# A change to a kernel

A Trainium2 kernel in raw Bass. Each change is traced through the code before it is run; then its result is given, and at the end why.

## The inputs

From the reference program:

~~~python
kernel_name = 'mk_perceiver_d1_seqx_r2_ac9f15'
~~~

The reference program's inputs, by name, type and shape:

~~~text
x: float32 [1, 256, 2048]
ctx_4096: float32 [1, 25088, 2048]
L0_attn_Wq: float32 [2048, 64, 32]
L0_attn_bq: float32 [64, 32]
L0_attn_Wk: float32 [2048, 64, 8]
L0_attn_bk: float32 [64, 8]
L0_attn_Wv: float32 [2048, 64, 8]
L0_attn_bv: float32 [64, 8]
L0_ffn_W_base: float32 [2048, 2048]
L0_ffn_b_base: float32 [2048]
L0_ffn_W_gate: float32 [8, 2048]
L0_ffn_A: float32 [8, 16, 2048]
L0_ffn_B: float32 [8, 2048, 16]
~~~

## The kernel

This version passes the check below. Parts that the changes do not touch are left out, as marked.

~~~python
from contextlib import ExitStack
import concourse.bass as bass
from concourse import mybir
F32 = mybir.dt.float32
U32 = mybir.dt.uint32
ALU = mybir.AluOpType
ACT = mybir.ActivationFunctionType
AX = mybir.AxisListType
F32R = mybir.dt.float32r
BF16 = mybir.dt.bfloat16
P = 128
BANK = 512
# ... lines 13 to 20 left out
SCORE_BANK = 2
MID_BANK = 4
OUT_BANK = 6
def perceiver_block(nc, x, ctx, wq, bq, wk, bk, wv, bv, w_base, b_base, w_gate, lora_a, lora_b, out):
    _, TOK, DIM = x.shape
    KEYS = ctx.shape[1]
    DH, HEADS = bq.shape
    KVH = bk.shape[1]
    REP = HEADS // KVH
    EXPERTS, RANK, _ = lora_a.shape
    OUTF = w_base.shape[0]
    TT = TOK // P
    DC = DIM // P
    KB = 512
    KT = KB // P
    NB = KEYS // KB
    PIECES = 4
    QKC = DH * KVH
    ER = EXPERTS * RANK
    AG = ER + EXPERTS
# ... lines 41 to 43 left out
    SQ = 32
    QR = P // SQ
    QF = DIM // QR
    RG = KB // SQ
    HALF = QF // 2
    CH = DC // 2
# ... lines 50 to 53 left out
    assert TT == 2 and QKC == BANK and ER == P and NB * KB == KEYS and NB % 2 == 1 and DIM == PIECES * BANK
    X_GROUPS = TT * DC // 4
    G_X0 = 0
    G_PT = G_X0 + X_GROUPS
    G_X1 = G_PT + TT * NB
# ... lines 59 to 69 left out
    PC = QKC // P
    BASE_W = FB * DC
# ... lines 72 to 80 left out
    def dve_splits(w):
        return DC * NB + sum(not by_pool(k) for k in range(w + 1))
    def pool_splits(w):
        return sum(by_pool(k) for k in range(w + 1))
    with ExitStack() as stack:
        def sem(name):
            return stack.enter_context(nc.semaphore(name))
# ... lines 88 to 93 left out
        def put(at, name, shape, dt=F32):
            return nc.alloc_sbuf_tensor_at(name, shape, dt, offset=at)
# ... lines 96 to 100 left out
        KIB = 1024
# ... lines 102 to 107 left out
        raw = put(at_raw, "raw", [P, 2, KT, BANK])
        quart = put(at_quart, "quart", [P, 2, RG, HALF])
        quart0 = put(at_lo, "quart0", [P, 2, RG, HALF])
        nat_hi = put(at_hi, "nat_hi", [P, PIECES, KT, BANK], F32R)
        nat_lo = put(at_lo, "nat_lo", [P, PIECES, KT, BANK], F32R)
# ... lines 113 to 116 left out
        probs = put(at_probs, "probs", [P, TT, KB])
        pt_hi = put(at_probs + 4 * KIB, "pt_hi", [P, TT, KT, P], F32R)
        pt_lo = put(at_probs + 8 * KIB, "pt_lo", [P, TT, KT, P], F32R)
        wq_in = put(at_probs + 12 * KIB, "wq_in", [P, DIM])
        wq_out = put(at_probs + 20 * KIB, "wq_out", [P, QKC])
        win = put(at_probs + 12 * KIB, "win", [P, P // SQ, DIM // QR])
        stage = put(at_probs + 20 * KIB, "stage", [P, 4 * P])
        stage2 = put(at_probs + 12 * KIB, "stage2", [P, 4 * P])
# ... lines 125 to 130 stand in the diff
        acc = put(at_acc, "acc", [P, TT, DIM])
        more_hi = put(at_acc, "more_hi", [P, RING_CH, KB], F32R)
        more_lo = put(at_acc + 8 * KIB, "more_lo", [P, RING_CH, KB], F32R)
        xt_hi = sb("xt_hi", [P, DC, TOK], F32R)
        xt_lo = sb("xt_lo", [P, DC, TOK], F32R)
# ... lines 136 to 138 left out
        iota8 = sb("iota8", [P, EXPERTS])
# ... lines 140 to 143 left out
        w_rows = (put(at_quart + 24 * KIB, "w_rows0", [P, KT, BANK]), put(at_probs + 12 * KIB, "w_rows1", [P, KT, BANK]),
                  put(at_raw, "w_rows2", [P, KT, BANK]), put(at_raw + 8 * KIB, "w_rows3", [P, KT, BANK]))
# ... lines 146 to 200 left out
        gate_e = late("gate_e", [P, TT, EXPERTS])
        gate_s = late("gate_s", [P, TT])
        gate_r = late("gate_r", [P, TT])
        gate_p = late("gate_p", [P, TT, EXPERTS])
# ... lines 205 to 209 left out
        pick = late("pick", [P, TT, 2, EXPERTS])
        route = late("route", [P, TT, EXPERTS])
# ... lines 212 to 222 left out
        lg = late("lg", [P, TT, EXPERTS])
# ... lines 224 to 226 left out
        ps = stack.enter_context(nc.psum_tensor("ps", [P, 8, BANK], F32))
# ... lines 228 to 231 left out
        wt_dram = nc.dram_tensor("wt_dram", (DC, P, OUTF), F32)
        wp_dram = nc.dram_tensor("wp_dram", (PC, P, OUTF), F32)
# ... lines 234 to 244 left out
        group_done = sem("group_done")
        hi_drained = sem("hi_drained")
        lo_drained = sem("lo_drained")
# ... lines 248 to 255 left out
        dve_step = sem("dve_step")
        var_ready = sem("var_ready")
        std_ready = sem("std_ready")
        xhat_ready = sem("xhat_ready")
        scores_ready = sem("scores_ready")
# ... lines 261 to 266 stand in the diff
        out_ready = sem("out_ready")
        acc_updated = sem("acc_updated")
        x_again = sem("x_again")
        win_loaded = sem("win_loaded")
        win_turned = sem("win_turned")
        win_half = sem("win_half")
        win_summed = sem("win_summed")
        wt_stored = [sem(f"wt_stored{k}") for k in range(5)]
# ... lines 275 to 317 left out
        wk_rows = wk.rearrange("(a c i) d h -> a i c (d h)", a=QR, i=SQ)
        wv_rows = wv.rearrange("(a c i) d h -> a i c (d h)", a=QR, i=SQ)
        wq_rows = wq_dram.rearrange("(a c i) n -> a i c n", a=QR, i=SQ)
# ... lines 321 to 323 left out
            return (more_lo if w >= MORE_W and w // RING_CH % 2 else ch_lo)[:, w % RING_CH, :]
        class Turn:
            def __init__(self, i, step, off=0):
                self.i, self.step, self.off, self.parity = i, step, off, (1 + step) % 2
                self.first = isinstance(i, int) and i < 0
# ... lines 329 to 334 stand in the diff
                return self.i * (2 * n) + n * (2 * self.off + 1 + self.step) + plus
        def x0_part(part, k):
            return part[:, k // TT * 4:k // TT * 4 + 4, k % TT * P:(k % TT + 1) * P]
        def piece_of(v, by_tiles):
            return (v % PIECES, v // PIECES) if by_tiles else (v // TT, v % TT)
        def out_bank(v, by_tiles):
            return END_BANKS[v] if by_tiles else OUT_BANK + v % 2
        FIRST = Turn(-1, 1)
        START = (Turn(0, 0), Turn(0, 1))
        PAIRS = (NB - 3) // 2
        WQ_PAIRS = DC // 2
# ... lines 346 to 352 stand in the diff
            with eng.Fori(1, WQ_PAIRS) as i:
                for step in range(2):
                    work(Turn(i, step))
        def in_w_pairs(eng, work):
            with eng.Fori(0, PAIRS - WQ_PAIRS) as m:
                for step in range(2):
                    work(Turn(m, step, WQ_PAIRS), m)
        block = stack.enter_context(nc.Block())
        @block.sync
        def _(sp):
            def load_rows(j, src):
                sp.dma_start(raw[:, j % 2], src).then_inc(raw_loaded[j], 16)
            def ctx_rows(row0, j):
                return ctx[0, bass.ds(row0, KB), j * BANK:(j + 1) * BANK].rearrange("(t p) d -> p t d", p=P)
            def load_quarters(h, src, to=quart, done=quart_loaded):
                for a in range(QR):
                    sp.dma_start(to[a * SQ:(a + 1) * SQ, h], src(a)).then_inc(done[h], 16)
            def ctx_quarter(row0, h):
                return lambda a: ctx[0, bass.ds(row0, KB), a * QF + h * HALF:a * QF + (h + 1) * HALF].rearrange(
                    "(r j) x -> j r x", j=SQ)
            def load_in_chunks(to, src, a, done):
                sp.dma_start(to.rearrange("p (c a i) -> p a c i", a=QR, i=SQ)[:, a],
                             src[:, a * QF:(a + 1) * QF].rearrange("p (c i) -> p c i", i=SQ)).then_inc(done, 16)
# ... lines 376 to 382 stand in the diff
                if k < 4:
                    to, of = wt_dram[4 * k:4 * k + 4, :, bass.ds(m * P, P)], stages[k % 2]
                else:
                    to, of = wp_dram[:, :, bass.ds(m * P, P)], stage2
                sp.dma_start(to.rearrange("c p o -> p c o"), of[:].rearrange("p (c o) -> p c o", c=4)).then_inc(wt_stored[k], 16)
# ... lines 388 to 395 left out
                load_rows(j, ctx_rows(0, j))
            load_quarters(1, ctx_quarter(KB, 1))
            for j in range(2):
                sp.wait_ge(nat_ready[j], 1)
                load_rows(j + 2, ctx_rows(0, j + 2))
# ... lines 401 to 410 stand in the diff
                    sp.wait_ge(nat_ready[j + 2], turn.times(1))
                    load_rows(j, ctx_rows(turn.times(KB), j))
                if step == 0:
                    store_turned(m, 0)
                next_quarters(turn, 1, quarter(turn.times(KB, KB), 1))
# ... lines 416 to 454 stand in the diff
                sp.dma_start(side_rows[0:1, col * QKC:(col + 1) * QKC],
                             b_.rearrange("(a d) h -> a (d h)", a=1)).then_inc(bias_loaded, 16)
            load_w_rows(0, wk_rows)
            sp.wait_ge(nat_ready[0], NB)
            load_rows(2, ctx_rows(last_row0, 2))
            store_turned(LAST_M, 4)
            sp.wait_ge(nat_ready[1], NB)
            load_rows(3, ctx_rows(last_row0, 3))
            for k in range(5):
                sp.wait_ge(wt_stored[k], 16 * (LAST_M + 1))
            load_w_rows(1, wk_rows)
            for j in range(2, PIECES):
                sp.wait_ge(nat_ready[j], NB)
# ... lines 468 to 470 left out
            for a in range(QR):
                load_in_chunks(side_rows[64:64 + EXPERTS, :], w_gate, a, gate_loaded)
            for n, rows in ((1, wq_rows), (2, wv_rows)):
                for j in range(PIECES):
                    sp.wait_ge(nat_ready[j], NB + n)
                    load_w_rows(j, rows)
            def store_qk(n, w, of):
                for t in range(TT):
                    sp.wait_ge(qk_split, TT * n + t + 1)
                    for at, slots in STACK_RUNS[w]:
                        sp.dma_start(qk_dram[w, t, at:at + slots.stop - slots.start].rearrange("s g m d -> m (s g) d"),
                                     of[:, t, slots].rearrange("p s (g d) -> p (s g) d", d=DH)).then_inc(qk_stored, 16)
            def heads_back(w, to):
                sp.wait_ge(qk_stored, 3 * TT * (2 - w) * 16)
                for m in range(0, P, SLICE):
                    for t in range(TT):
                        at = P // TT * t
                        sp.dma_start(to[at:at + STACK, m:m + SLICE],
                                     qk_dram[w, t, :, :, m:m + SLICE].rearrange("s g m d -> (s g) m d")).then_inc(qk_back, 16)
            store_qk(0, 1, k_nat)
            sp.wait_ge(nat_ready[0], NB + 3)
            for a in range(QR):
                load_in_chunks(a_nat[:], lora_a.rearrange("e r d -> (e r) d"), a, a_loaded)
            sp.wait_ge(nat_ready[1], NB + 3)
            heads_back(1, k_t)
            store_qk(1, 0, q_nat)
            for j in range(2, PIECES):
                sp.wait_ge(nat_ready[j], NB + 3)
# ... lines 499 to 507 left out
        def _(pool):
            pool.memset(ident[:, :], 0.0).then_inc(consts_set, 1)
            pool.memset(ones[:, :], 1.0).then_inc(consts_set, 1)
            pool.iota(iota8[:, :], [[1, EXPERTS]], base=0, channel_multiplier=0,
# ... lines 512 to 520 left out
            def lo_piece(j, ready):
                pool.wait_ge(nat_hi_ready, ready)
                for t in range(KT):
                    last = pool.tensor_tensor(nat_lo[:, j, t], raw[:, j % 2, t], nat_hi[:, j, t].bitcast(F32), ALU.subtract)
                last.then_inc(nat_ready[j], 1)
            def split_block(turn, pieces=range(PIECES)):
                for j in pieces:
                    lo_piece(j, turn.times(PIECES, j + 1))
# ... lines 529 to 531 left out
            with pool.Fori(0, WQ_PAIRS) as i:
                for step in range(2):
                    pool.dma_start(wq_in[:], wq[bass.ds(i * (2 * P) + step * P, P)].rearrange("p d h -> p (d h)")
                                   ).then_inc(wq_loaded, 16)
                    split_block(Turn(i, step), range(2))
                    pool.wait_ge(wq_loaded, i * 32 + 16 * step + 16)
                    pool.tensor_tensor(w4[:, :, 0], w4[:, :, 0], w4[:, :, 1], ALU.add).then_inc(wq_half, 1)
                    pool.tensor_tensor(w4[:, :, 2], w4[:, :, 2], w4[:, :, 3], ALU.add).then_inc(wq_half, 1)
                    pool.wait_ge(wq_half, i * 4 + 2 * step + 2)
                    pool.tensor_tensor(wq_out[:], w4[:, :, 0], w4[:, :, 2], ALU.add).then_inc(wq_summed, 1)
                    pool.wait_ge(wq_summed, i * 2 + step + 1)
                    pool.dma_start(wq_dram[bass.ds(i * (2 * P) + step * P, P)], wq_out[:]).then_inc(wq_stored, 16)
                    pool.wait_ge(wq_stored, i * 32 + 16 * step + 16)
                    split_block(Turn(i, step), range(2, PIECES))
            win4 = win[:].rearrange("p r (n j) -> p (r n) j", j=REP)
            def sum_win(m):
# ... lines 548 to 551 left out
                pool.wait_ge(wt_stored[2], m * 16 + 16)
                pool.tensor_tensor(stage[:], win4[:, :, 0], win4[:, :, 2], ALU.add).then_inc(win_summed, 1)
            def w_pair(turn, m):
                if turn.step == 1:
# ... lines 556 to 558 left out
            for turn in REST:
                w_pair(turn, LAST_M)
            for j in (0, 2):
                pool.wait_ge(nat_hi_ready, NB * PIECES + j + 1)
                for t in range(KT):
                    last = pool.tensor_tensor(nat_lo[:, j, t], w_rows[j][:, t], nat_hi[:, j, t].bitcast(F32), ALU.subtract)
                last.then_inc(nat_ready[j], 1)
            def load_base(w):
                if w < BASE_W:
                    of = wt_dram[w % DC, :, w // DC * KB:(w // DC + 1) * KB]
                else:
                    of = wp_dram[w % PC, :, (w - BASE_W) // PC * KB:((w - BASE_W) // PC + 1) * KB]
                if w < RING_TR:
                    pool.wait_ge(chunk_split, DC * NB - RING_TR + w + 1)
                elif by_pool(w - RING_TR):
# ... lines 574 to 576 left out
                pool.dma_start(tr[:, w % RING_TR, :], of).then_inc(base_loaded[w % RING_TR], 16)
            def lo_base(w):
                pool.wait_ge(chunk_hi, DC * NB + w + 1)
# ... lines 580 to 584 left out
            pool.wait_ge(lo_drained, G_A)
            def sums(src, out, rows, before):
                quads = src[rows].rearrange("p (n j) -> p n j", j=REP)
                first, second = half_sum[0][rows], half_sum[1][rows]
                pool.tensor_tensor(first, quads[:, :, 0], quads[:, :, 1], ALU.add).then_inc(a_summed, 1)
                pool.tensor_tensor(second, quads[:, :, 2], quads[:, :, 3], ALU.add).then_inc(a_summed, 1)
                pool.wait_ge(a_summed, before + 2)
                for c in range(PC):
                    cols = slice(c * P, (c + 1) * P)
                    to = out[rows, cols].rearrange("p (a b g) -> p b a g", a=QR, b=PC)
                    pool.tensor_tensor(to, first[:, cols].rearrange("p (b a g) -> p b a g", a=QR, b=PC),
                                       second[:, cols].rearrange("p (b a g) -> p b a g", a=QR, b=PC),
                                       ALU.add).then_inc(a_summed, 1)
                pool.wait_ge(a_summed, before + 2 + PC)
            pool.wait_ge(gate_loaded, 16 * QR)
            sums(side_rows, gate_sum, slice(64, 64 + EXPERTS), 0)
            pool.wait_ge(a_loaded, 16 * QR)
# ... lines 602 to 611 left out
            def add_bias(piece):
                t, cols = piece // FB, slice(piece % FB * KB, (piece % FB + 1) * KB)
                if piece == 0:
                    pool.wait_ge(bias_loaded, 4 * 16)
                    pool.wait_ge(group_done, G_GSUM + 1)
# ... lines 617 to 624 left out
        def _(act):
            def bank4(bank):
                return ps[:, bank, :].rearrange("p (a m) -> p a m", a=4)
            def hi_group(g, bank, dst, src):
                act.wait_ge(group_done, g + 1)
                act.copy(dst, src).then_inc(hi_drained, 1)
            def plain_group(h, dst):
                act.wait_ge(plain_done, h + 1)
                act.copy(dst, bank4(PLAIN_BANK + h % 2)).then_inc(plain_drained, 1)
            def hi_x_tile(g0, tile):
                for k in range(tile * X_GROUPS // TT, (tile + 1) * X_GROUPS // TT):
                    hi_group(g0 + k, X1_BANKS[k], xt_hi[:, (k % 4) * 4:(k % 4) * 4 + 4, (k // 4) * P:(k // 4 + 1) * P],
                             bank4(X1_BANKS[k]))
# ... lines 638 to 645 left out
            def hi_piece(j, loads, free, users):
                act.wait_ge(raw_loaded[j], loads)
                if users is not None:
                    act.wait_ge(users, free)
                act.copy(nat_hi[:, j], raw[:, j % 2]).then_inc(nat_hi_ready, 1)
# ... lines 651 to 670 stand in the diff
                    hi_chunk(turn.times(DC, c), c)
                    if c == LEAD and not turn.first:
                        for q in range(TT):
                            softmax(turn, q)
                    if c == (7 if turn.second else 5) and not turn.first:
                        for q in range(TT):
                            probs_group(turn, q)
                    if c in late:
                        late_row_piece(turn, late[c])
                    rows = FIRST_ROWS if turn.first else SECOND_ROWS if turn.second else ROWS
# ... lines 681 to 685 left out
            act.activation(early_exp[:, 0:1], ones[:, 0:1], ACT.Exp)
            for k in range(X_GROUPS):
                hi_group(G_X0 + k, X0_BANKS[k % X_RING], x0_part(xt_hi, k), bank4(X0_BANKS[k % X_RING]))
# ... lines 689 to 695 left out
            for turn in REST:
                iteration(turn)
            end = Turn(NB // 2, 0)
# ... lines 699 to 701 left out
            probs_group(end, 0)
            late_row_piece(end, 3)
            probs_group(end, 1)
# ... lines 705 to 708 left out
            def wk_piece(j):
                w_piece(0, j, out_ready, 8 * (NB - 1) + PIECES + j + 1)
# ... lines 711 to 723 left out
            def first_parts(n, to):
                for t in range(TT):
                    act.wait_ge(qkv_done, n * TT + t + 1)
                    act.copy(to[:, t, PART_SLOTS[n][0]].rearrange("p (g d) -> p g d", g=KVH),
                             ps[:, QKV_BANKS[n] + t, :].rearrange("p (d g) -> p g d", g=KVH)).then_inc(qk_part1, 1)
            def second_parts(n, to):
                for t in range(TT):
                    act.wait_ge(qk_rested, n * TT + t + 1)
                    act.copy(to[:, t, PART_SLOTS[n][1]], qk_rest[:, t]).then_inc(qk_part2, 1)
            def hi_base(w):
                act.wait_ge(base_loaded[w % RING_TR], 16 * (w // RING_TR + 1))
                act.wait_ge(chunk_used, DC * NB + users_before(w))
# ... lines 736 to 739 left out
            def keep_base(ob):
                act.wait_ge(base_first, ob + 1)
                if ob == 0:
                    act.wait_ge(qk_stored, 12 * 16)
                    act.wait_ge(group_done, G_GSUM + 1)
                act.activation(base_x[:, 0, ob * KB:(ob + 1) * KB], ps[:, 0, :], ACT.Copy,
# ... lines 746 to 759 left out
            src = ps[:, QKV_BANKS[2], :].rearrange("p (d g) -> p g d", g=KVH)
            act.copy(v_dup[:, 0, :, 0, :], src).then_inc(v_copied[0], 1)
            act.copy(v_dup[:, 0, :, 1, :], src).then_inc(v_copied[0], 1)
            def v_group(k):
                t, half = k // 2, k % 2
                act.wait_ge(plain_done, H_V + k + 1)
                for j in range(2):
                    rows, col = slice(DH * j, DH * (j + 1)), (KVH + 1) * j + 4 * half
                    tokens = bank4(PLAIN_BANK + k % 2)[rows].rearrange("p g (m j) -> p g m j", j=2)[:, :, :, j]
# ... lines 769 to 771 left out
            def exponent(o):
                act.wait_ge(att_shifted, o + 1)
                act.activation(att_e[:, o % 2, :], att_e[:, o % 2, :], ACT.Exp, scale=SCALE).then_inc(att_exped, 1)
            for w in range(RING_CH, PRE_W + RING_CH):
                hi_base(w)
                k = w - RING_CH
                if k in A_AFTER:
                    for g in A_AFTER[k]:
                        hi_group(G_A + g, G_A + g, ag_hi[:, 4 * g:4 * g + 4, 0:ER], bank4(MID_BANK + (G_A + g) % 2))
# ... lines 781 to 783 left out
                if k == SUM_AFTER:
                    act.wait_ge(nat_ready[1], NB + 3)
# ... lines 786 to 829 left out
            for t in range(TT):
                act.activation(router_x[:, t, :], ps[:, t, 0:AG], ACT.Copy, scale=ln_b[:, t:t + 1]).then_inc(router_kept, 1)
            for t in range(TT):
                deviation(2, t)
            act.activation(warm[:, 1:2], ones[:, 0:1], ACT.Exp)
            for w in range(MORE_W + RING_CH, MORE_W + RING_CH + EXP_AT):
                hi_base(w)
            for t in range(TT):
                act.wait_ge(gate_max, 1)
                act.activation(gate_e[:, t, :], lg[:, t, :], ACT.Exp, bias=gate_m[:, t:t + 1],
# ... lines 840 to 843 left out
            act.copy(hw_t[:, :, :], ps[:, MID_BANK, 2 * P:4 * P].rearrange("p (t m) -> p t m", t=TT)).then_inc(hwt_ready, 1)
        @block.vector
        def _(dve):
            chain = [0]
            end = Turn(NB // 2, 0)
# ... lines 849 to 852 left out
            def bank4(bank):
                return ps[:, bank, :].rearrange("p (a m) -> p a m", a=4)
            def lo_group(g, dst, src, hi):
                dve.wait_ge(hi_drained, g + 1)
                dve.tensor_tensor(dst, src, hi.bitcast(F32), ALU.subtract).then_inc(lo_drained, 1)
            def lo_x_tile(g0, tile):
                for k in range(tile * X_GROUPS // TT, (tile + 1) * X_GROUPS // TT):
                    c, t = slice((k % 4) * 4, (k % 4) * 4 + 4), slice((k // 4) * P, (k // 4 + 1) * P)
                    lo_group(g0 + k, xt_lo[:, c, t], bank4(X1_BANKS[k]), xt_hi[:, c, t])
# ... lines 862 to 864 left out
            def factors(n, tiles, last, inverse, other, of=var_eps):
                dve.wait_ge(std_ready, TT * n + last + 1)
                link(dve.reciprocal(inverse[:, tiles], std[:, tiles]))
                link(dve.tensor_tensor(other[:, tiles], of[:, tiles], inverse[:, tiles], ALU.mult))
# ... lines 869 to 871 left out
            def normalise(t, src, dst):
                to = dst[:, t, :].rearrange("p (c a i) -> p a c i", a=QR, i=SQ)
                from_ = src[:, t, :].rearrange("p (a c i) -> p a c i", a=QR, i=SQ)
                dve.tensor_scalar(to, from_, mean_var[:, t, 0:1], ln_a[:, t:t + 1],
# ... lines 876 to 886 left out
            def lo_x0(k):
                lo_group(G_X0 + k, x0_part(xt_lo, k), bank4(X0_BANKS[k % X_RING]), x0_part(xt_hi, k))
            for k in range(X_GROUPS - LEAD):
                lo_x0(k)
            def transpose_chunk(number, c, blocks):
# ... lines 892 to 894 left out
                if c % CH == 0:
                    if zeroth:
                        dve.wait_ge(quart0_loaded[c // CH % 2], 16 * QR)
                    else:
                        dve.wait_ge(quart_loaded[c // CH % 2], blocks)
                src = (quart0 if zeroth else quart)[:, c // CH % 2].rearrange("p r (c i) -> p c r i", i=SQ)[:, c % CH]
                dve.transpose(tr[:, c % RING_TR, :].rearrange("p (r i) -> p r i", i=SQ), src).then_inc(chunk_transposed, 1)
# ... lines 902 to 911 left out
            def maximum(turn, q):
                new, old = 1 - turn.parity, turn.parity
                if q == 0:
                    dve.wait_ge(max_ready, turn.times(TT))
                    dve.wait_ge(scores_ready, turn.times(1))
                else:
                    dve.wait_ge(chunk_used, turn.times(DC))
                dve.tensor_reduce(blk_max[:, q:q + 1], ps[:, SCORE_BANK + TT * new + q, :], AX.X, ALU.max,
                                  negate=True).then_inc(blkmax_ready, 1)
                dve.wait_ge(blkmax_ready, turn.times(TT, q + 1 - TT))
                dve.tensor_tensor(neg_max[:, new, q:q + 1], neg_max[:, old, q:q + 1],
                                  blk_max[:, q:q + 1], ALU.min).then_inc(max_ready, 1)
            def rescale(turn):
                dve.wait_ge(acc_updated, turn.times(8, 2 - 8))
                dve.wait_ge(denom_ready, turn.times(1))
                dve.wait_ge(alpha_ready, turn.times(TT))
                dve.tensor_tensor(denom_s[:, :], denom[:, :], alpha[:, 1 - turn.parity, :], ALU.mult).then_inc(denom_scaled, 1)
                dve.wait_ge(denom_scaled, turn.times(1))
                dve.tensor_tensor(denom[:, :], denom_s[:, :], row_sum[:, :], ALU.add).then_inc(denom_ready, 1)
            def add_pieces(turn, vs):
                for v in vs:
                    dc, q = piece_of(v, turn.over)
                    piece = acc[:, q, dc * BANK:(dc + 1) * BANK]
                    dve.wait_ge(out_ready, turn.times(8, v + 1 - 8))
                    dve.scalar_tensor_tensor(piece, piece, alpha[:, 1 - turn.parity, q:q + 1],
                                             ps[:, out_bank(v, turn.over), :],
                                             ALU.mult, ALU.add).then_inc(acc_updated, 1)
            def add_late_piece(turn, v):
                dc, q = piece_of(v, False)
                piece = acc[:, q, dc * BANK:(dc + 1) * BANK]
# ... lines 942 to 950 stand in the diff
                    dve.wait_ge(win_loaded, m * 64 + 64)
                elif k < 4:
                    if k >= 2:
                        dve.wait_ge(wt_stored[k - 2], m * 16 + 16)
                else:
                    dve.wait_ge(win_summed, m + 1)
                if k < 4:
                    src, dst = win[:].rearrange("p r (c i) -> p c r i", i=SQ)[:, 4 * k:4 * k + 4], stages[k % 2]
                else:
                    src, dst = stage[:].rearrange("p (r c i) -> p c r i", r=4, i=SQ), stage2
                dve.transpose(dst[:].rearrange("p (c r j) -> p c r j", c=4, j=SQ), src).then_inc(win_turned, 1)
            def iteration(turn, m=None):
                lagging = not turn.first and not turn.second
                if not turn.first:
                    for q in range(TT):
# ... lines 966 to 979 stand in the diff
                        add_pieces(turn, (ADD_AFTER[c],))
                    if m is not None and (turn.step, c) in TURN_AFTER:
                        turn_win(m, TURN_AFTER[turn.step, c])
            iteration(FIRST)
            for turn in START:
# ... lines 985 to 987 left out
            for turn in REST:
# ... lines 989 to 991 left out
            add_pieces(REST[1], (4,))
            for v in (5, 6):
                add_late_piece(end, v)
            probs_group(end, 0)
            add_late_piece(end, 7)
            rescale(end)
            dve.wait_ge(denom_ready, NB + 1)
# ... lines 999 to 1011 left out
            def finish_piece(v):
                dc, q, cols = piece_at(v)
                dve.wait_ge(dve_step, rescaled[v])
                dve.wait_ge(out_ready, end.times(8, v + 1 - 8))
                dve.scalar_tensor_tensor(acc[:, q, cols], ps[:, out_bank(v, True), :], denom_s[:, q:q + 1], acc[:, q, cols],
                                         ALU.mult, ALU.add).then_inc(acc_updated, 1)
                dve.wait_ge(acc_updated, 8 * (NB - 1) + 2 + v + 1)
# ... lines 1019 to 1021 left out
            def normalise_half(t, half):
                to = x_nat[:, t, half * DIM // 2:(half + 1) * DIM // 2].rearrange("p (c a i) -> p a c i", a=QR, i=SQ)
                from_ = acc[:, t, :].rearrange("p (a c i) -> p a c i", a=QR, i=SQ)[:, :, half * CH:(half + 1) * CH]
                dve.tensor_scalar(to, from_, mean_var[:, t, 0:1], ln_a[:, t:t + 1],
                                  ALU.subtract, ALU.mult).then_inc(xhat_ready, 1)
            def lo_w_piece(n, j):
                dve.wait_ge(nat_hi_ready, (NB + n) * PIECES + j + 1)
# ... lines 1029 to 1031 left out
            probs_group(end, 1)
# ... lines 1033 to 1054 left out
            def rests(n, of):
                for t in range(TT):
# ... lines 1057 to 1059 left out
                    dve.tensor_tensor(qk_rest[:, t].rearrange("p (g d) -> p g d", g=KVH),
                                      ps[:, QKV_BANKS[n] + t, :].rearrange("p (d g) -> p g d", g=KVH),
                                      of[:, t, PART_SLOTS[n][0]].rearrange("p (g d) -> p g d", g=KVH),
                                      ALU.subtract).then_inc(qk_rested, 1)
            def third_parts(n, of):
                for t in range(TT):
                    dve.wait_ge(qk_part2, TT * n + t + 1)
                    dve.tensor_tensor(of[:, t, PART_SLOTS[n][2]], qk_rest[:, t], of[:, t, PART_SLOTS[n][1]], ALU.subtract).then_inc(qk_split, 1)
            def lo_base(w):
                dve.wait_ge(chunk_hi, DC * NB + w + 1)
                dve.tensor_tensor(w_lo(w), tr[:, w % RING_TR, :], w_hi(w).bitcast(F32),
                                  ALU.subtract).then_inc(chunk_split, 1)
            def keep_base(ob):
                dve.wait_ge(chunk_used, DC * (NB + ob + 1))
                if ob == 0:
                    dve.wait_ge(qk_stored, 12 * 16)
                    dve.wait_ge(group_done, G_GSUM + 1)
                dve.tensor_scalar(base_x[:, 1, ob * KB:(ob + 1) * KB], ps[:, 1, :], ln_b[:, 1:2], None,
# ... lines 1078 to 1091 left out
            src = ps[:, QKV_BANKS[2] + 1, :].rearrange("p (d g) -> p g d", g=KVH)
            dve.tensor_copy(v_dup[:, 1, :, 0, :], src).then_inc(v_copied[1], 1)
            dve.tensor_copy(v_dup[:, 1, :, 1, :], src).then_inc(v_copied[1], 1)
# ... lines 1095 to 1190 left out
            for t in range(TT):
                last = dve.tensor_tensor(router_u[:, t, :], router_x[:, t, :], ps[:, MID_BANK + t, 0:AG], ALU.add)
# ... lines 1193 to 1200 left out
            link(dve.tensor_tensor(gate_p[:, :, :], gate_e[:, :, :],
                                   gate_r[:, :].unsqueeze(2).broadcast_to([P, TT, EXPERTS]), ALU.mult))
# ... lines 1203 to 1220 left out
            for t in range(TT):
                dve.tensor_tensor(hw[:, t, :].rearrange("p (e r) -> p e r", e=EXPERTS),
                                  router_u[:, t, 0:ER].rearrange("p (e r) -> p e r", e=EXPERTS),
                                  route[:, t, :].unsqueeze(2).broadcast_to([P, EXPERTS, RANK]),
# ... lines 1225 to 1235 left out
            def result(ob):
                for t in range(TT):
                    piece = slice(ob * KB, (ob + 1) * KB)
                    dve.wait_ge(base_done, TT * ob + t + 1)
                    dve.scalar_tensor_tensor(x2_b[:, t, piece], ps[:, SUM_BANKS[ob] + t, :], ln3_a[:, t:t + 1], x2_b[:, t, piece],
# ... lines 1241 to 1252 left out
        def _(pe):
            def product(bank, a_hi, a_lo, b_hi, b_lo, start, stop=False):
                out_ = ps[:, bank, 0:b_hi.shape[-1]]
# ... lines 1256 to 1258 left out
            def group(g, bank, ins, back=RING):
                if not isinstance(g, int) or g >= back:
                    pe.wait_ge(lo_drained, g + 1 - back)
                for a, src in enumerate(ins):
                    last = pe.transpose(ps[:, bank, a * P:(a + 1) * P], src, ident[:, :])
                last.then_inc(group_done, 1)
            def x_groups(n, g0, src, tiles=range(TT)):
                for k in [k for k in range(X_GROUPS) if k // 4 in tiles]:
                    if k % 2 == 0:
                        pe.wait_ge(xhat_ready, TT + k // 2 + 1)
                    if k % 4 == 0 or k == 6:
                        pe.wait_ge(acc_updated, 8 * (NB - 1) + 2 + PIECES + k // 3)
                    group(g0 + k, X1_BANKS[k], back=k + 1 if k < X_RING else X_RING, ins=
                          [src[:, k // 4, ((k % 4) * 4 + a) * P:((k % 4) * 4 + a + 1) * P] for a in range(4)])
            def x_part(part, c, t):
                return part[:, c, t * P:(t + 1) * P]
            def plain_group(h, ins):
                if h >= 2:
                    pe.wait_ge(plain_drained, h - 1)
                for a, src in enumerate(ins):
                    last = pe.transpose(ps[:, PLAIN_BANK + h % 2, a * P:(a + 1) * P], src, ident[:, :])
# ... lines 1280 to 1287 left out
            def chunk_scores(turn, c):
                if turn.first and c % 4 == 0:
                    pe.wait_ge(lo_drained, G_X0 + TT * (c // 4 + 1))
                pe.wait_ge(chunk_split, turn.times(DC, c + 1))
                for q in range(TT):
                    last = product(SCORE_BANK + TT * turn.parity + q, x_part(xt_hi, c, q), x_part(xt_lo, c, q),
                                   ch_hi[:, c % RING_CH, :], ch_lo[:, c % RING_CH, :], start=(c == 0), stop=(c == DC - 1))
                    if q == 0 and c == DC - 1:
                        last.then_inc(scores_ready, 1)
                last.then_inc(chunk_used, 1)
            def probs_group(turn, q):
                pe.wait_ge(probs_ready, turn.times(TT, q + 1 - TT))
                group(turn.times(TT, G_PT + q - TT), q, [probs[:, q, a * P:(a + 1) * P] for a in range(4)])
# ... lines 1301 to 1306 stand in the diff
                pe.wait_ge(nat_ready[dc], turn.times(1))
                if not turn.over or v < TT:
                    pe.wait_ge(acc_updated, turn.times(8, v + 1 - 8))
                for t in range(KT):
                    last = product(out_bank(v, turn.over), pt_hi[:, q, t, :], pt_lo[:, q, t, :],
                                   nat_hi[:, dc, t, :], nat_lo[:, dc, t, :], start=(t == 0), stop=(t == KT - 1))
                last.then_inc(out_ready, 1)
            def late_piece(turn, v):
                dc, q = piece_of(v, False)
                pe.wait_ge(nat_ready[dc], turn.times(1, -1))
                pe.wait_ge(acc_updated, turn.times(8, v + 1 - 16))
                for t in range(KT):
                    last = product(out_bank(v, False), pt_hi[:, q, t, :], pt_lo[:, q, t, :],
                                   nat_hi[:, dc, t, :], nat_lo[:, dc, t, :], start=(t == 0), stop=(t == KT - 1))
                last.then_inc(out_ready, 1)
            def iteration(turn):
                lagging = not turn.first and not turn.second
                for c in range(DC):
# ... lines 1325 to 1331 stand in the diff
                    if c in pieces and not turn.first:
                        weighted_piece(turn, pieces[c])
            iteration(FIRST)
            for turn in START:
                iteration(turn)
            in_pairs(pe, iteration)
            in_w_pairs(pe, lambda turn, m: iteration(turn))
            for turn in REST:
                iteration(turn)
            end = Turn(NB // 2, 0)
            for q in range(TT):
                late_piece(end, 6 + q)
                probs_group(end, q)
# ... lines 1345 to 1350 left out
            def projection(n, c, t):
# ... lines 1352 to 1356 left out
                elif c % 4 == 3 and t == TT - 1:
                    last.then_inc(w_used, 1)
            def projection_bias(n, t):
                pe.matmul(ps[:, QKV_BANKS[n] + t, :], bias_ones[n], bias[n], start=True, stop=False)
            pe.wait_ge(bias_loaded, 3 * 16)
            pe.wait_ge(acc_updated, 8 * (NB - 1) + 2 + PIECES)
            for t in range(TT):
                pe.wait_ge(lo_drained, G_X1 + X_GROUPS // TT * t + (1 if t else PIECES))
                projection_bias(0, t)
                for c in range(DC):
                    if c % 4 == 0:
                        pe.wait_ge(nat_ready[c // 4], NB + 1)
                        pe.wait_ge(lo_drained, G_X1 + X_GROUPS // TT * t + c // 4 + 1)
# ... lines 1370 to 1372 left out
            for n in (1, 2):
                if n == 1:
                    pe.wait_ge(acc_updated, 8 * NB + 2)
# ... lines 1376 to 1379 left out
                for c in range(DC):
                    if c % 4 == 0:
                        pe.wait_ge(nat_ready[c // 4], NB + n + 1)
# ... lines 1383 to 1400 left out
            def pair_scores(o):
                for t in range(TT):
                    for m in range(8 * o, 8 * o + 8):
                        at = slice(P // TT * t, P // TT * t + STACK)
                        last = pe.matmul(ps[64 * t:64 * t + DH, MID_BANK + o % 2, (m % 8) * DH:(m % 8 + 1) * DH],
# ... lines 1406 to 1408 left out
            def chunk_cols(src, c):
                return src[:, c * P:(c + 1) * P]
            def gate_group(g, src, count):
                pe.wait_ge(lo_drained, g - 1)
                for c in range(count):
                    last = pe.transpose(ps[:, MID_BANK + g % 2, c * EXPERTS:(c + 1) * EXPERTS],
                                        chunk_cols(src[64:64 + EXPERTS], c),
                                        ident[64:64 + EXPERTS, 64:64 + EXPERTS])
                last.then_inc(group_done, 1)
            for w in range(PRE_W):
                base_chunk(w)
                if w in A_AFTER:
                    if 0 in A_AFTER[w]:
                        pe.wait_ge(a_loaded, 16 * QR)
# ... lines 1423 to 1425 left out
                if w == GATE_AFTER:
                    pe.wait_ge(gate_loaded, 16 * QR)
# ... lines 1428 to 1440 left out
                if w == PRE_W - 2:
                    pe.wait_ge(qk_back, 16 * 2 * TT * (P // SLICE))
                    pe.wait_ge(lo_drained, G_GSUM + 1)
                    pair_scores(0)
            pair_scores(1)
            def rows_out(oo):
# ... lines 1447 to 1449 left out
                for mm in range(4):
                    col = (oo % 8 // 2 * 4 + mm) * 2 * (KVH + 1)
                    for t in range(TT):
                        last = pe.matmul(ps[64 * t:64 * t + DH, OUT_BANK + oo % 2, col:col + 2 * (KVH + 1)],
# ... lines 1454 to 1456 left out
            def router_chunks(first, end_):
                for c in range(first, end_):
# ... lines 1459 to 1465 left out
            for o in range(OCT + 2):
# ... lines 1467 to 1472 left out
                if 1 <= o <= OCT:
                    pe.wait_ge(att_exped, o)
                    plain_group(h_att(o - 1), [att_e[:, (o - 1) % 2, a * P:(a + 1) * P] for a in range(4)])
                    if o == B_STEP:
                        pe.wait_ge(b_loaded, 16 * EXPERTS)
# ... lines 1478 to 1489 left out
            for g in range(KVH):
                last = pe.transpose(ps[:, MID_BANK + g // 4, (g % 4) * P:(g % 4 + 1) * P], o_norm[:, g, :], ident[:, :])
# ... lines 1492 to 1499 left out
            for t in range(TT):
                pe.wait_ge(lo_drained, G_OC + t + 1)
# ... lines 1502 to 1515 left out
            def experts_out(ob):
                for t in range(TT):
                    pe.matmul(ps[:, SUM_BANKS[ob] + t, :], hw_t[:, t, :], b_t[:, ob * KB:(ob + 1) * KB],
# ... lines 1519 to 1524 left out
            for t in range(TT):
                last = pe.transpose(ps[:, MID_BANK, (2 + t) * P:(3 + t) * P], hw[:, t, :], ident[:, :])
# ... lines 1527 to 1533 left out
PART_SLOTS = ((2, 1, 0), (0, 1, 2))
STACK_RUNS = (((0, slice(0, 3)), (3, slice(0, 2)), (5, slice(0, 1))), ((0, slice(0, 3)), (3, slice(1, 3)), (5, slice(2, 3))))
QKV_BANKS = (6, 4, 6)
SUM_BANKS = (6, 2, 0, 4)
A_AFTER = {1: (0, 1), 3: (2, 3)}
GATE_AFTER = 5
# ... lines 1540 to 1546 stand in the diff
_INS = ["x", "ctx_4096", "L0_attn_Wq", "L0_attn_bq", "L0_attn_Wk", "L0_attn_bk", "L0_attn_Wv", "L0_attn_bv",
        "L0_ffn_W_base", "L0_ffn_b_base", "L0_ffn_W_gate", "L0_ffn_A", "L0_ffn_B"]
def kernel(**inputs):
    import numpy as np
    import concourse.bacc as bacc
# ... lines 1552 to 1562 left out
~~~

## The check

Each version is built for the chip and then run in the instruction-level simulator with its race detector on. The run must end, and the outputs must be finite and agree with the reference within bounds. A version can fail by a data race, a semaphore race, a deadlock, NaN or inf, wrong values, a read of memory that it has not written, or a refusal by the build. The simulator fills memory that was never written with NaN and refuses most reads of bytes that still belong to an earlier tile.

## Change 1, to the kernel above

~~~diff
--- before.py
+++ after.py
@@ -125,6 +125,7 @@
         stages = (stage, sb("stage_b", [P, 4 * P]))
         at_b = room(8 * KIB)
         b_nat = put(at_b, "b_nat", [P, DC, ER])
+        quads = put(at_b, "quads", [P, TT, QR, P])
         x1_sum = put(at_b, "x1_sum", [P, TT, QKC])
         scrap = put(at_b + 4 * KIB, "scrap", [P, TT, QKC])
         at_acc = room(16 * KIB)
@@ -261,6 +262,7 @@
         blkmax_ready = sem("blkmax_ready")
         max_ready = sem("max_ready")
         probs_ready = sem("probs_ready")
+        probs_moved = [sem(f"probs_moved{q}") for q in range(TT)]
         alpha_ready = sem("alpha_ready")
         denom_scaled = sem("denom_scaled")
         denom_ready = sem("denom_ready")
@@ -329,6 +331,7 @@
                 self.last = isinstance(i, int) and 2 * i + 1 + step == NB - 1
                 self.over = isinstance(i, int) and 2 * i + 1 + step == NB
                 self.second = isinstance(i, int) and 2 * i + 1 + step == 1
+                self.by_dma = not (self.first or self.second or self.over)
             def times(self, n, plus=0):
                 if isinstance(self.i, int):
                     return n * (2 * self.i + 1 + self.step) + plus
@@ -346,7 +349,7 @@
         LAST_M = PAIRS - WQ_PAIRS
         assert LAST_M == OUTF // P - 1
         REST = (Turn(PAIRS, 0), Turn(PAIRS, 1))
-        PIECE_AFTER = {5: 0, 7: 1, 9: 2, 11: 3, 13: 4, 15: 5}
+        PIECE_AFTER = {6: 0, 8: 1, 9: 2, 11: 3, 13: 4, 15: 5}
         LATE_AFTER = {0: 6, 1: 7}
         SECOND_PIECE_AFTER = {7: 0, 8: 1, 9: 2, 11: 3, 13: 4, 15: 5}
         def in_pairs(eng, work):
@@ -376,7 +379,7 @@
             def load_win(m):
                 for a in range(QR):
                     sp.dma_start(win[a * SQ:(a + 1) * SQ],
-                                 w_base[bass.ds(m * P, P), a * QF:(a + 1) * QF].rearrange("(r j) x -> j r x", j=SQ)
+                                 w_base[bass.ds((m + 1) * P - P, P), a * QF:(a + 1) * QF].rearrange("(r j) x -> j r x", j=SQ)
                                  ).then_inc(win_loaded, 16)
             def store_turned(m, k):
                 sp.wait_ge(win_turned, m * 5 + k + 1)
@@ -401,10 +404,19 @@
             def next_quarters(turn, h, src):
                 sp.wait_ge(chunk_transposed, turn.times(DC, CH * (h + 1)))
                 load_quarters(h, src)
+            def move_probs(turn, q):
+                sp.wait_ge(probs_ready, turn.times(TT, q + 1 - TT))
+                for b in range(QR):
+                    sp.dma_start(quads[b * SQ:(b + 1) * SQ, q], probs[:, q, b * P:(b + 1) * P]).then_inc(probs_moved[q], 16)
             def next_block(turn, m=None):
                 step = turn.step if m is not None else None
+                if turn.by_dma:
+                    for q in range(TT):
+                        move_probs(turn, q)
                 quarter = ctx_quarter
                 next_quarters(turn, 0, quarter(turn.times(KB, KB), 0))
+                if step == 0:
+                    load_win(m)
                 if step == 1:
                     store_turned(m, 3)
                 for j in range(2):
@@ -416,39 +428,37 @@
                 if step == 0:
                     store_turned(m, 1)
                 for j in range(2):
+                    if j == 1 and step == 1:
+                        sp.wait_ge(wt_stored[4], m * 16 + 16)
                     sp.wait_ge(nat_ready[j], turn.times(1, 1))
                     load_rows(j + 2, ctx_rows(turn.times(KB), j + 2))
                     if j == 0 and step == 1:
                         store_turned(m, 4)
                 if step == 0:
                     store_turned(m, 2)
-                if step == 1:
-                    for k in (3, 4):
-                        sp.wait_ge(wt_stored[k], m * 16 + 16)
-                    load_win(m + 1)
             for turn in START:
                 next_block(turn)
             in_pairs(sp, next_block)
             sp.wait_ge(wq_stored, 16 * DC)
-            load_win(0)
             in_w_pairs(sp, next_block)
             def load_expert(e):
                 sp.dma_start(b_nat[:, :, e * RANK:(e + 1) * RANK],
                              lora_b[e].rearrange("(o p) r -> p o r", p=P)).then_inc(b_loaded, 16)
             next_block(REST[0], LAST_M)
-            for e in range(EXPERTS // 2):
-                load_expert(e)
             def load_w_rows(j, src):
                 for a in range(QR):
                     sp.dma_start(w_rows[j][a * SQ:(a + 1) * SQ], src[a][:, 4 * j:4 * j + 4, :]).then_inc(w_rows_loaded[j], 16)
             last_row0 = REST[1].times(KB)
+            for q in range(TT):
+                move_probs(REST[1], q)
             sp.wait_ge(chunk_transposed, DC * (NB - 1) + CH)
             store_turned(LAST_M, 3)
             for j in range(2):
                 sp.wait_ge(nat_ready[j + 2], NB - 1)
                 load_rows(j, ctx_rows(last_row0, j))
             sp.dma_start(x_nat[:], x_dram).then_inc(x_again, 16)
-            for e in range(EXPERTS // 2, EXPERTS):
+            sp.wait_ge(lo_drained, G_PT + TT * (NB - 1))
+            for e in range(EXPERTS):
                 load_expert(e)
             sp.wait_ge(chunk_transposed, DC * NB)
             for col, b_ in enumerate((bk, bv)):
@@ -651,20 +661,28 @@
             def softmax(turn, q):
                 new, old = 1 - turn.parity, turn.parity
                 act.wait_ge(max_ready, turn.times(TT, q + 1))
-                act.activation(probs[:, q, :], ps[:, SCORE_BANK + TT * new + q, :], ACT.Exp,
+                to, of = probs[:, q, :], ps[:, SCORE_BANK + TT * new + q, :]
+                if turn.by_dma:
+                    to = to.rearrange("p (b t j) -> p t b j", b=QR, t=KT)
+                    of = of.rearrange("p (t b j) -> p t b j", b=QR, t=KT)
+                act.activation(to, of, ACT.Exp,
                                bias=neg_max[:, new, q:q + 1],
                                accum_out=row_sum[:, q:q + 1]).then_inc(probs_ready, 1)
                 act.activation(alpha[:, new, q:q + 1], neg_max[:, old, q:q + 1], ACT.Exp,
                                bias=neg_max[:, new, q:q + 1], scale=-1.0).then_inc(alpha_ready, 1)
             def probs_group(turn, q):
-                hi_group(turn.times(TT, G_PT + q - TT), q, pt_hi[:, q], bank4(q))
+                if turn.by_dma:
+                    act.wait_ge(out_ready, turn.times(8, 6 + q + 1 - 16))
+                    hi_group(turn.times(TT, G_PT + q - TT), q, pt_hi[:, q], probs[:, q].rearrange("p (t m) -> p t m", t=KT))
+                else:
+                    hi_group(turn.times(TT, G_PT + q - TT), q, pt_hi[:, q], bank4(q))
             def row_piece(turn, j):
                 hi_piece(j, turn.times(16, 16), turn.times(8, 2 * j + 2 - 8), None if turn.first else out_ready)
             def late_row_piece(turn, j):
                 hi_piece(j, turn.times(16), turn.times(8, 2 * j + 2 - 16), None if turn.second else out_ready)
             FIRST_ROWS = {16: 0, 18: 1}
             SECOND_ROWS = {15: 0, 18: 1}
-            ROWS = {11: 0, 15: 1}
+            ROWS = {12: 0, 15: 1}
             def iteration(turn):
                 late = {} if turn.first else {8: 2, 11: 3} if turn.second else {LEAD: 2, 7: 3}
                 for c in range(LEAD, DC if turn.last else DC + LEAD):
@@ -942,9 +960,14 @@
                 dve.wait_ge(out_ready, turn.times(8, v + 1 - 16))
                 dve.scalar_tensor_tensor(piece, piece, alpha[:, turn.parity, q:q + 1], ps[:, out_bank(v, False), :],
                                          ALU.mult, ALU.add).then_inc(acc_updated, 1)
+            def turn_probs(turn, q):
+                dve.wait_ge(probs_moved[q], turn.times(16 * QR, -16 * QR))
+                dve.transpose(probs[:, q].rearrange("p (t i a) -> p t a i", t=KT, a=QR),
+                              quads[:, q].rearrange("p a (t j) -> p t a j", t=KT)).then_inc(group_done, 1)
             def probs_group(turn, q):
-                lo_group(turn.times(TT, G_PT + q - TT), pt_lo[:, q], bank4(q), pt_hi[:, q])
-            ADD_AFTER = {9: 0, 11: 1, 13: 2, 15: 3, 17: 4}
+                src = probs[:, q].rearrange("p (t m) -> p t m", t=KT) if turn.by_dma else bank4(q)
+                lo_group(turn.times(TT, G_PT + q - TT), pt_lo[:, q], src, pt_hi[:, q])
+            ADD_AFTER = {10: 0, 12: 1, 13: 2, 15: 3, 17: 4}
             ADD_LATE_AFTER = {3: 5, 5: 6, 7: 7}
             def turn_win(m, k):
                 if k == 0:
@@ -966,14 +989,17 @@
                         maximum(turn, q)
                 for c in range(LEAD, DC if turn.last else DC + LEAD):
                     lo_chunk(turn.times(DC, c), c)
+                    if c in ADD_LATE_AFTER and lagging:
+                        add_late_piece(turn, ADD_LATE_AFTER[c])
+                    if c == (7 if turn.second else 5) and not turn.first:
+                        if turn.by_dma:
+                            for q in range(TT):
+                                turn_probs(turn, q)
+                        for q in range(TT):
+                            probs_group(turn, q)
                     n = c + AHEAD
                     if n < DC or not turn.last:
                         transpose_chunk(turn.times(DC, n), n, turn.times(16 * QR, 16 * QR * (n // DC)))
-                    if c == (7 if turn.second else 5) and not turn.first:
-                        for q in range(TT):
-                            probs_group(turn, q)
-                    if c in ADD_LATE_AFTER and lagging:
-                        add_late_piece(turn, ADD_LATE_AFTER[c])
                     if c == 7 and not turn.first:
                         rescale(turn)
                     if c in ADD_AFTER and not turn.first:
@@ -1301,6 +1327,8 @@
             def weighted_piece(turn, v):
                 if turn.over and v in (0, PIECES - 1):
                     pe.wait_ge(lo_drained, turn.times(TT, G_PT - 1 + (v > 0)))
+                elif turn.by_dma and v < TT:
+                    pe.wait_ge(lo_drained, turn.times(TT, G_PT - 1 + v))
                 elif v == 0:
                     pe.wait_ge(lo_drained, turn.times(TT, G_PT))
                 dc, q = piece_of(v, turn.over)
@@ -1325,7 +1353,7 @@
                     chunk_scores(turn, c)
                     if c in LATE_AFTER and lagging:
                         late_piece(turn, LATE_AFTER[c])
-                    if c == (3 if turn.second else 1) and not turn.first:
+                    if c == 3 and turn.second:
                         for q in range(TT):
                             probs_group(turn, q)
                     pieces = SECOND_PIECE_AFTER if turn.second else PIECE_AFTER
@@ -1540,7 +1568,7 @@
 SUM_AFTER = 6
 GSUM_AFTER = 7
 V_AFTER = {9: (0, 1), 11: (2, 3)}
-TURN_AFTER = {(0, 8): 0, (0, 12): 1, (0, 16): 2, (1, 4): 3, (1, 14): 4}
+TURN_AFTER = {(0, 8): 0, (0, 12): 1, (0, 16): 2, (1, 4): 3, (1, 10): 4}
 BIAS_AFTER = {22 + 4 * i: i for i in range(8)}
 SUM_AT = (10, 11)
 EXP_AT = 2
~~~

### Trace

1. Hunks in order.
- `quads` [P, TT, QR, P] (4 KiB) at `at_b`, over the first half of `b_nat` and over `x1_sum`.
- `probs_moved[q]`, two semaphores.
- `by_dma` on Turn.
- `PIECE_AFTER` pieces 0 and 1 move to c=6 and c=8.
- `load_win` indexes rows `(m + 1) * P - P`.
- SP gains `move_probs`. `load_win(m)` moves into step 0. The tail wait for `wt_stored[3]` and `wt_stored[4]` becomes one for `wt_stored[4]` before the j=1 load. The expert loads move behind `lo_drained`.
- ACT writes `probs` permuted, and `probs_group` copies from SBUF. `ROWS` moves 0 to c=12.
- DVE gains `turn_probs`, which increments `group_done`. `ADD_AFTER` shifts.
- DVE's iteration is reordered.
- PE waits per q for pieces 0 and 1, and transposes probs only in the second turn and at the end.
- `TURN_AFTER` moves turn 4 from c=14 to c=10.

2. Which turns take the new path? With n = 2i+1+step, first is n=0, second n=1 and over n=NB. So `by_dma` covers n=2 (START[1]) to NB-1 (REST[1]). SP calls `move_probs` for START[1], the symbolic pairs, REST[0], and explicitly for REST[1]. Each turn adds 64 to `probs_moved[q]`, and DVE waits `times(64, -64)` = 64(n-1): 64 at n=2, 128 at n=3, 64(NB-2) at the last. The counts agree.

3. Is the transpose right? ACT stores P[p][key t·128+b·32+j] at column b·128+t·32+j. The DMA copies [128,128] into [32,4,128]. In linear order p = 4i+a, so `quads[b*32+i, q, a, t*32+j]` holds that value for row 4i+a. The DVE 32×32 block transpose over (t, a) writes partition b·32+j, column t·128+4i+a. So partition κ, column (t, m) holds P[m][t·128+κ], exactly what `bank4(q)` held. The two DMA sides have equal element counts but different shapes. The Trainium skill does not state a rule against that; it describes the engine split from each side's slowest dim (32 and 128, so k=16).

4. Is `probs` overwritten too early? `turn_probs` writes `probs[:, q]` after all four moves of that q have landed. ACT reads it after `group_done`. DVE's subtraction follows `hi_drained`. The softmax of n+1 waits `max_ready`, which follows `scores_ready` n+1, which PE gives after pieces 0 and 1 have waited `lo_drained` G_PT+2n-1 and G_PT+2n. Both readers are then done. `quads` is rewritten only after that softmax, so the same chain covers it.

5. Is `pt_hi` free? Late pieces 6 and 7 of the previous block read it. ACT waits `out_ready` ≥ 8(n-2)+7+q, precisely those pieces. `pt_lo` follows through `hi_drained`.

6. Can different increments meet a `group_done` wait? PE supplies n=1, DVE n=2..NB-1, and PE again from n=NB. DVE's n=2 transpose follows its own n=1 subtraction, hence PE's n=1 increments. PE's end group waits `probs_ready` of NB, behind DVE's last. The sequence is ordered.

7. Does the new path close a cycle? Softmax n on ACT at c=LEAD needs DVE's `maximum`, which needs scores from iteration n-1. SP reaches `move_probs(n)` after `nat_ready[1]` ≥ n, given at c=15 of turn n-1 (c=18 for n=2). DVE's c=5 stop needs the moves and ACT's copy; ACT needs late pieces 6 and 7, which PE issues after chunks 0 and 1. Late 7 needs piece 5 added, at DVE c=3. Piece 1 at PE c=8 needs late 7 added, at DVE c=7. ACT's row 0 at c=12 needs piece 1. No cycle appears.

8. `b_nat` over `quads`: the loads wait `lo_drained` ≥ G_PT+2(NB-1), reached by the second subtraction of n=NB-1, later than the last read of `quads`. SP has issued that turn's raw loads of pieces 0 and 1 before, so nothing there waits on it in return.

9. `load_win(m)` against earlier readers of `win`. For m=0, `wq_stored` ≥ 16·DC has freed the aliased `wq_in`. For m ≥ 1, SP has waited `wt_stored[4]` ≥ 16m (m-1's store). That store followed `win_turned` 5(m-1)+5, hence all turns, and `win_summed`. `stage2`, which aliases the start of `win`, has been read. The reload is safe.

10. The removed wait also had a second client. Is `stages[1]` still protected? `stages = (stage, stage_b)` and `dst = stages[k % 2]`, so k=1 and k=3 write `stage_b`. `store_turned(m, 3)` reads it by DMA and increments only `wt_stored[3]`. In `turn_win`, k=0 waits `win_loaded`, k=2 and k=3 wait `wt_stored[0]` and `wt_stored[1]`, and k=1 waits for nothing. Before, the path was: SP waits `wt_stored[3]` ≥ 16m+16, then `load_win(m + 1)`, then `win_loaded`, then k=0, then k=1. Now only `wt_stored[4]` stands before that load.

11. First trips. At m=0 step 1, SP issues store 3 reading `stage_b` (increment to `wt_stored[3]`), later store 4 reading `stage2`, and waits `wt_stored[4]` ≥ 16. At m=1 step 0, SP loads `win`; DVE at c=8 does k=0 after `win_loaded` ≥ 128, and at c=12 does k=1, writing `stage_b`. No printed wait on `wt_stored[3]` lies between; its only remaining wait is SP's `16 * (LAST_M + 1)` after the loop. Pool's printed wait in `sum_win` is on `wt_stored[2]`; four of its lines are left out, so a wait there cannot be excluded.

12. Does store 4's completion order store 3's read? The Trainium skill's DMA page says that completion is not FIFO per issuing engine and that the ordering an author has is the completion semaphore. It does grant that, within one queue of one engine, a later descriptor's completion means an earlier one has finished reading. Both stores come from SP over 128 partitions, so the chip itself would very likely be safe. A detector that orders accesses by semaphores sees no edge from store 3 to DVE's write.

13. Remaining places. Turn 4 at c=10 needs Pool's sum, which needs k=3 (c=4) and store 2, issued at the end of step 0. The order inside `w_pair` is left out. The dropped `wt_stored[3]` does not touch `stage`, whose store 2 Pool waits for.

14. Weighing: layout, counts, `probs`, `quads` and `b_nat` close. The one open access is DVE's k=1 write to `stage_b` against the previous m's store 3, which lost its semaphore edge. The forecast is a data race reported at m=1; a pass remains possible if the detector credits queue order for reads or a left-out Pool line waits for that store.

Verdict before the run: it fails with a data race (chance of passing: 40 in 100).

### Result

The version passed the check. It also gave the right result on a Trainium2 chip.

## Why change 1 passed

A near version failed with a data race:

~~~text
RaceCondition: Single-core race (core 0)
WRITE(probs_57) without proper synchronization with prior op READ(probs_57) which is Activation instruction #67, but this WRITE is only synchronized with Activation instructions through #66.
Prior Instruction I-1550 : ACT TensorCopy wait:S[group_done]>=11 out=[dt.float32r@pt_hi_58_set:[[1024, 128], [1, 512]]] in=[dt.float32@probs_57_set:[[1024, 128], [1, 512]]]  update:S[hi_drained]++1
Current Instruction I-2997 : DVE StreamTranspose wait:S[probs_moved0]>=64 out=[dt.float32@probs_57_set:[[1024, 128], [128, 4], [1, 4], [4, 32]]] in=[dt.float32@quads_67_set:[[1024, 128], [32, 4], [128, 4], [1, 32]]]  update:S[group_done]++1
~~~

From that version to this one:

~~~diff
--- before.py
+++ after.py
@@ -380,5 +380,5 @@
                 for a in range(QR):
                     sp.dma_start(win[a * SQ:(a + 1) * SQ],
-                                 w_base[bass.ds(m * P, P), a * QF:(a + 1) * QF].rearrange("(r j) x -> j r x", j=SQ)
+                                 w_base[bass.ds((m + 1) * P - P, P), a * QF:(a + 1) * QF].rearrange("(r j) x -> j r x", j=SQ)
                                  ).then_inc(win_loaded, 16)
             def store_turned(m, k):
@@ -414,8 +414,8 @@
                     for q in range(TT):
                         move_probs(turn, q)
+                quarter = ctx_quarter
+                next_quarters(turn, 0, quarter(turn.times(KB, KB), 0))
                 if step == 0:
                     load_win(m)
-                quarter = ctx_quarter
-                next_quarters(turn, 0, quarter(turn.times(KB, KB), 0))
                 if step == 1:
                     store_turned(m, 3)
@@ -429,4 +429,6 @@
                     store_turned(m, 1)
                 for j in range(2):
+                    if j == 1 and step == 1:
+                        sp.wait_ge(wt_stored[4], m * 16 + 16)
                     sp.wait_ge(nat_ready[j], turn.times(1, 1))
                     load_rows(j + 2, ctx_rows(turn.times(KB), j + 2))
@@ -435,7 +437,4 @@
                 if step == 0:
                     store_turned(m, 2)
-                if step == 1:
-                    for k in (3, 4):
-                        sp.wait_ge(wt_stored[k], m * 16 + 16)
             for turn in START:
                 next_block(turn)
@@ -1355,5 +1354,5 @@
                     if c in LATE_AFTER and lagging:
                         late_piece(turn, LATE_AFTER[c])
-                    if c == (3 if turn.second else 1) and not turn.first:
+                    if c == 3 and turn.second:
                         for q in range(TT):
                             probs_group(turn, q)
@@ -1570,5 +1569,5 @@
 GSUM_AFTER = 7
 V_AFTER = {9: (0, 1), 11: (2, 3)}
-TURN_AFTER = {(0, 8): 0, (0, 12): 1, (0, 16): 2, (1, 4): 3, (1, 14): 4}
+TURN_AFTER = {(0, 8): 0, (0, 12): 1, (0, 16): 2, (1, 4): 3, (1, 10): 4}
 BIAS_AFTER = {22 + 4 * i: i for i in range(8)}
 SUM_AT = (10, 11)
~~~

The riskiest place is `group_done`. For `by_dma` turns it must be raised by DVE's `turn_probs`, because ACT's `hi_group` waits `group_done` ≥ g+1 before copying `probs` into `pt_hi`.

With `X_GROUPS` = 8, `G_PT` is 8. The eight x0 groups and PE's two groups of n=1 make 10. For n=2, q=0, g is 10, so ACT waits for 11. That increment must be DVE's transpose.

PE's guard `if c == 3 and turn.second:` ensures it: PE adds nothing in turns 2 to NB-1.

The near version kept `if c == (3 if turn.second else 1) and not turn.first:`. There PE also raised `group_done` at c=1 of turn 2, so PE's increment could meet ACT's wait for 11. The message fits: I-1550 (ACT, `group_done` >= 11) reads `probs`, and I-2997 (DVE, `probs_moved0` >= 64, turn 2) writes it with no order between them. The message names this pair; PE as the extra source follows from the code.

Handovers between the two sources are ordered. DVE's turn-2 transpose follows its own n=1 subtraction, which waits on `hi_drained`. PE's end groups wait on `probs_ready` of NB, after DVE's last transpose. The deciding rule, that a counting wait does not know who incremented, comes from the code.

The trace in hindsight. Step 12 went wrong, and step 14 rested on it. Step 12 paraphrased the page's read-order sentence, granted that the chip would very likely be safe, then assumed that the detector "sees no edge from store 3 to DVE's write". Nothing printed supported that.

The DMA page says more: the semaphore increment is a strongly ordered write, landing only after every earlier write from that SDMA engine. `store_turned(m, 3)` and `store_turned(m, 4)` are both issued from SP, in that order, with 128 partitions as slowest dim on each side, so k is 16 for both. `sp.wait_ge(wt_stored[4], m * 16 + 16)` therefore covers store 3 on all 16 engines. `load_win`, `win_loaded` and DVE's order carry this to the k=1 write of `stage_b`. The passing run reports no race there; that the detector credits this same path is likely, not shown.

Step 6 had closed the real risk correctly. Step 7 left out the new `wt_stored[4]` wait. It is behind that store's own issue at j=0, so it does not wait on a later SP instruction.

To carry over. When a producer moves to another engine but keeps its counting semaphore, check that the old producer stops in exactly those turns. When a DMA wait is dropped, check whether a later same-queue store over the same engines already covers it by its strongly ordered increment.
